# A change to a kernel

A Trainium2 kernel in raw Bass. Each change is traced through the code before it is run; then its result is given, and at the end why.

## The inputs

From the reference program:

~~~python
kernel_name = 'mk_seq_preln_d1_jaxref_r4_8b9ab8'
~~~

The reference program's inputs, by name, type and shape:

~~~text
L0_attn_x: float32 [2, 1024, 512]
L0_attn_Wq: float32 [512, 64]
L0_attn_Wk: float32 [512, 64]
L0_attn_Wv: float32 [512, 128]
L0_attn_Wo: float32 [128, 512]
L0_attn_Wb: float32 [512, 64]
L0_attn_bb: float32 [64]
L0_attn_Wd: float32 [512, 64]
L0_attn_bd: float32 [64]
L0_ffn_w1: float32 [1408, 512]
L0_ffn_w2: float32 [1408, 512]
L0_ffn_w3: float32 [512, 1408]
~~~

## The kernel

This version passes the check below. Parts that the changes do not touch are left out, as marked.

~~~python
import concourse.bass as bass
from concourse import mybir
from contextlib import ExitStack
class Steps:
    def __init__(self):
        self.n = 0
    def next(self):
        self.n += 1
        return self.n
def build_gated_delta_ternary_ffn(nc, x, Wq, Wk, Wv, Wo, Wb, bb, Wd, bd, w1, w2, w3, out):
    f32, f16, u32 = mybir.dt.float32, mybir.dt.float16, mybir.dt.uint32
    ALU, ACT, AX = mybir.AluOpType, mybir.ActivationFunctionType, mybir.AxisListType
    B, T, D = x.shape
    K, V, H = Wq.shape[1], Wv.shape[1], w1.shape[0]
    P = 128
    C = T // P
    DT, HT = D // P, H // P
    G = C // 2
    NL = 7
    FRONT = C - 2
    LN_EPS, Q_EPS = 1e-5, 1e-8
    WN = HT * D
    QU = 4
    SL = WN // QU
    XS = 2048.0
    HS = 64.0
    QS = 3
# ... lines 28 to 33 left out
    with ctx:
        def sb(name, shape, dt=f32):
            return ctx.enter_context(nc.sbuf_tensor(name, shape, dt))
        def pb(name, dt=f32, n=512):
            return ctx.enter_context(nc.psum_tensor(name, [P, n], dt))
        def sem(name):
            return ctx.enter_context(nc.semaphore(name))
        x_sb = sb("x_sb", [P, B, C, D])
        XT = DT * 512
        w_nat = sb("w_nat", [P, 3 * WN + XT])
        nat = [w_nat[:, at:at + WN] for at in (0, WN + XT, 2 * WN + XT)]
# ... lines 45 to 49 left out
        bias = sb("bias", [P, 2])
        store = sb("store", [P, C, 6 * P])
        X = sb("X", [P, NL, 2 * P])
        tot = sb("tot", [P, 2, P])
        tmk = sb("tmk", [P, 2, 2 * 2 * P])
        xn = sb("xn", [P, B, D])
        xn2 = sb("xn2", [P, B, D])
        xs = sb("xs", [P, B, 2, D], f16)
        xnT = sb("xnT", [P, 2, DT, B, P])
        stats, stats2 = sb("stats", [P, B, 6]), sb("stats2", [P, B, 6])
        mv, mv2 = sb("mv", [P, B, 2]), sb("mv2", [P, B, 2])
        ve, rs0, rs1 = sb("ve", [P, B]), sb("rs0", [P, B]), sb("rs1", [P, B])
        rs, rs2 = sb("rs", [P, B]), sb("rs2", [P, B])
        rconst = sb("rconst", [P, 6, B])
        idle = sb("idle", [P, 4 * C])
        ident = sb("ident", [P, P])
        ones = sb("ones", [P, P])
        mask = sb("mask", [P, NL, P // 2])
        sc = sb("sc", [P, B, P])
        abs_part = sb("abs_part", [P, 3, QU])
        abs_sum = sb("abs_sum", [P, 3])
        thr = sb("thr", [P, 2, 3])
        under = sb("under", [P, 3, D], f16)
        q12, q3 = sb("q12", [P, QS, 2, D], f16), sb("q3", [P, QS, D], f16)
        GT = sb("GT", [P, P])
        S = sb("S", [P, V])
        oT = sb("oT", [P, B, P])
# ... lines 77 to 102 left out
        consts = sem("consts")
        resid_ready = sem("resid_ready")
        pool_steps, dve_steps, act_steps = sem("pool_steps"), sem("dve_steps"), sem("act_steps")
        stats_ready, rstd_ready, xn_ready = sem("stats_ready"), sem("rstd_ready"), sem("xn_ready")
        tile_T = sem("tile_T")
        xnT0_ready, xnT1_ready = sem("xnT0_ready"), sem("xnT1_ready")
        proj_done, v_done, v_stored = sem("proj_done"), sem("v_done"), sem("v_stored")
# ... lines 110 to 118 left out
        scores_ready, gt_ready, o_done = sem("scores_ready"), sem("gt_ready"), sem("o_done")
        state_ready, oT_ready, attn_done = sem("state_ready"), sem("oT_ready"), sem("attn_done")
        stats2_ready, rstd2_ready, xn2_ready = sem("stats2_ready"), sem("rstd2_ready"), sem("xn2_ready")
        xhi_ready, xlo_ready, xT_in = sem("xhi_ready"), sem("xlo_ready"), sem("xT_in")
        gate_done, up_done = sem("gate_done"), sem("up_done")
        sig_ready, hid_ready, hi_ready, lo_ready = (sem("sig_ready"), sem("hid_ready"), sem("hi_ready"),
                                                    sem("lo_ready"))
        down_done, y_ready, y_stored = sem("down_done"), sem("y_ready"), sem("y_stored")
        def kept(c, a, b):
            return store[:, c, a * P:b * P]
# ... lines 129 to 132 left out
        def F(c, l):
            return FG(c, l)[:, 0:P]
        def Gk(c, l):
            return FG(c, l)[:, P:2 * P]
        def half(b):
            return slice(b * K, (b + 1) * K)
        def second(ap, l):
            return ap.rearrange("p (n two h) -> p n two h", two=2, h=2 ** l)[:, :, 1, :]
        def level(ap, l):
            return ap.rearrange("p (n h) -> p n h", h=2 ** l)
# ... lines 143 to 151 left out
        def scratch(c):
            return scratch_front if c < FRONT else scratch_tail[c - FRONT]
        def turned(c):
            return (xnT if c < FRONT else xnT_tail)[:, c % 2, :, :, :]
        def t_bank(c, b):
            return bank[b] if c < FRONT else pd
        def z_bank(c):
            return bank[2] if c < FRONT else pd
        def wo_bank(c, b):
            return bank[b] if c < 2 else pab[b]
        UNITS = HT + DT
        PE_AFTER = {"levels": (2, 8), "o": (4, 10), "wo": (5, 11)}
        DVE_AFTER = {"chain0": (0, 6), "chain1": (1, 7), "masks": (2, 8), "state": (4, 10),
                     "norm2": (5, 11), "apply": (6, 12), "xlo": (7, 13)}
        ACT_AFTER = {"gt": (2, 8), "oT": (4, 10), "xhi": (7, 13)}
        TAIL_G = 1
        PE_TAIL = {"turn0": (5, 9), "turn1": (6, 10), "z": (7, 11), "v": (8, 12)}
        ACT_TAIL = {"turned0": (6, 10), "zcopy": (8, 12), "exps": (11, 12)}
        DVE_TAIL = {"mean_var": (2, 5), "norm": (3, 8), "turned1": (7, 11), "gates": (12, 13),
                    "vcopy": (8, 12)}
        W12_AT = {u: (u + 4,) for u in range(HT - 4)}
        W3_AT = {3: (0,), 4: (1,), 5: (2,), 6: (3,), 7: (4, 5), 8: (6, 7), 9: (8, 9), 10: (10,)}
        def stages(after, u):
            return [(s, k) for s in after for k in range(2) if after[s][k] == u]
        def tile(c, b):
            return x_sb[:, b, c, :]
        def xT_tile(c, b):
            at = 2 * (c % 2) + b
            return xT[:, c // 2, :, :, at * P:(at + 1) * P].rearrange("p s t n -> p (s t) n")
        def tiles(ap):
            return ap.rearrange("p (t n) -> p t n", t=DT)
        carried = Steps()
        def carry_wait():
            n = carried.next()
            nc.vector.memset(idle[:, n - 1:n], 0.0)
        block = ctx.enter_context(nc.Block())
        @block.sync
        def _(sp_):
            def load_x(c):
                for b in range(B):
                    sp_.dma_start(x_sb[:, b, c, :], x_v[:, b, c, :]).then_inc(x_in[c], 16)
# ... lines 193 to 220 left out
            load_w(2, 1)
            sp_.dma_start(wo[:, :], Wo).then_inc(wo_in, 16)
            load_x(6)
            load_x(7)
            def turn_x(c):
                for b in range(B):
                    sp_.wait_ge(xlo_ready, B * c + b + 1)
                    sp_.dma_start_transpose(xT_tile(c, b), xs[:, b, :, :].rearrange("p s n -> p (s n)")
                                            ).then_inc(xT_in, 16)
            def turn_w12(j):
                sp_.wait_ge(quantised12, j + 1)
                sp_.dma_start_transpose(w12T[:, :, j * P:(j + 1) * P],
                                        q12[:, j % QS, :, :].rearrange("p a n -> p (a n)")
                                        ).then_inc(w12_in[j % QS], 16)
            def turn_w3(j):
                sp_.wait_ge(quantised3, j + 1)
                sp_.dma_start_transpose(w3T[:, j, :].rearrange("p (t n) -> p t n", t=DT), q3[:, j % QS, :]
                                        ).then_inc(w3_in[j % QS], 16)
            def store_y(g, m):
                sp_.wait_ge(y_ready, 4 * g + m + 1)
                sp_.dma_start(out_v[:, m % 2, 2 * g + m // 2, :],
                              x_sb[:, m % 2, 2 * g + m // 2, :]).then_inc(y_stored, 16)
            turn_x(0)
            turn_w12(0)
            turn_x(1)
            for j in range(1, 4):
                turn_w12(j)
            for g in range(G):
                for u in range(UNITS):
                    if g == 0:
# ... lines 251 to 258 left out
                    if u >= HT:
                        store_y(g, u - HT)
            sp_.wait_ge(y_stored, 16 * 4 * G)
        @block.gpsimd
        def _(pool):
            st = Steps()
            def link(ins):
                ins.then_inc(pool_steps, 1)
                pool.wait_ge(pool_steps, st.next())
            nc.gpsimd.memset(ones[:, :], 1.0)
            for n, value in enumerate((LN_EPS, -0.5, -0.5, 1.5, -0.5 * XS, 1.5 * XS)):
                nc.gpsimd.memset(rconst[:, n, :], value)
            nc.gpsimd.memset(tmk[:, :, :], 1.0)
            nc.gpsimd.memset(sc[:, :, :], 0.0)
            nc.gpsimd.memset(S[:, :], 0.0)
            link(nc.gpsimd.memset(ident[:, :], 0.0))
            nc.gpsimd.affine_select(out=ident[:, :], in_=ident[:, :], compare_op=ALU.not_equal,
                                    fill=1.0, base=0, pattern=[[-1, P]], channel_multiplier=1
                                    ).then_inc(consts, 1)
            def make_masks(levels):
                for l in levels:
                    h, n = 2 ** l, P // 2 ** (l + 1)
                    m = level(mask[:, l, :], l)
                    link(nc.gpsimd.affine_select(out=m, in_=level(ones[:, 0:P // 2], l),
                                                     compare_op=ALU.is_ge, fill=0.0, base=0,
                                                     pattern=[[-2 * h, n], [0, h]], channel_multiplier=1))
                    nc.gpsimd.affine_select(out=m, in_=m, compare_op=ALU.is_gt, fill=0.0, base=h,
                                            pattern=[[2 * h, n], [0, h]], channel_multiplier=-1)
            def rstd(mv, rs, scale, out_sem):
                k = 2 if scale == 1.0 else 4
                def op(out, a, b, alu):
                    return nc.gpsimd.tensor_tensor(out[:, :], a, b, alu)
                link(op(ve, mv[:, :, 1], rconst[:, 0, :], ALU.add))
                link(op(rs0, ve[:, :], rconst[:, 1, :], ALU.pow))
                link(op(rs1, rs0[:, :], rs0[:, :], ALU.mult))
                link(op(rs1, rs1[:, :], ve[:, :], ALU.mult))
                link(op(rs1, rs1[:, :], rconst[:, k, :], ALU.mult))
                link(op(rs1, rs1[:, :], rconst[:, k + 1, :], ALU.add))
                op(rs, rs1[:, :], rs0[:, :], ALU.mult).then_inc(out_sem, 1)
            def norm(c):
                pool.wait_ge(stats_ready, c + 1)
                if c > 0:
                    pool.wait_ge(xn_ready, c)
                rstd(mv, rs, 1.0, rstd_ready)
            def gates(c):
                s = scratch(c)
                pool.wait_ge(z_ready, c + 1)
                pool.wait_ge(u_ready, c + 1)
                nc.gpsimd.tensor_tensor(s.sp[:, 0, :], s.u_1, s.e_d, ALU.subtract)
                link(nc.gpsimd.tensor_tensor(s.sp[:, 1, :], s.z_pos, s.z_ln, ALU.add))
                link(nc.gpsimd.tensor_tensor(s.sp[:, 1, :], s.sp[:, 1, :], s.sp[:, 0, :], ALU.subtract))
                nc.gpsimd.tensor_tensor(kept(c, 2, 3), s.sp[:, 1, :], s.zkd[:, 0, :], ALU.mult)
                nc.gpsimd.tensor_copy(kept(c, 0, 1), s.zqb[:, 0, :])
                pool.wait_ge(beta_ready, c + 1)
                nc.gpsimd.tensor_tensor(kept(c, 1, 2), s.zqb[:, 0, :], kept(c, 3, 4),
                                        ALU.mult).then_inc(stored, 1)
            def fetch(c):
                pool.wait_ge(beta_ready, c + 1)
                if c > 1:
                    pool.wait_ge(state_ready, c - 1)
                for l in range(NL):
                    t = (kept(c, 3, 4) if l == 0 else tot_of(c, l)).rearrange("p (n two) -> p n two", two=2)
                    m = factors(c, l).rearrange("p (a n two) -> p a n two", a=2, two=2)
                    prod = nc.gpsimd.tensor_tensor(tot_of(c, l + 1), t[:, :, 0], t[:, :, 1], ALU.mult)
                    if l < NL - 1:
                        prod.then_inc(pool_steps, 1)
                    nc.gpsimd.tensor_copy(m[:, 0, :, 1], t[:, :, 0])
                    turn = nc.gpsimd.tensor_copy(m[:, 1, :, 0], t[:, :, 1])
                    if l < NL - 1:
                        pool.wait_ge(pool_steps, st.next())
                turn.then_inc(factors_ready, 1)
            def norm2(c):
                pool.wait_ge(stats2_ready, c + 1)
                if c > 0:
                    pool.wait_ge(xn2_ready, c)
                rstd(mv2, rs2, XS, rstd2_ready)
            make_masks(range(4, NL))
            norm(0)
            make_masks(range(2, 4))
            norm(1)
            make_masks(range(2))
            for c in range(FRONT):
                if c + 2 < FRONT:
                    norm(c + 2)
                if c in (1, 2):
                    fetch(c - 1)
                if c == FRONT - 1:
                    norm2(0)
                gates(c)
            norm2(1)
            def low(n):
                pool.wait_ge(hi_ready, n)
                nc.gpsimd.tensor_tensor(hid[:, 1, n - 1, :], hid32[:, (n - 1) % 2, :], hid[:, 0, n - 1, :],
                                        ALU.subtract).then_inc(lo_ready, 1)
            for u in range(UNITS):
                if 1 <= u <= HT:
                    low(u)
                if u in (0, 3):
                    fetch(2 + u // 3)
                if u in (6, 12):
                    norm2(1 + u // 6)
            for g in range(1, G - 1):
                fetch(2 * g + 2)
                if g == TAIL_G:
                    norm(FRONT)
                norm2(2 * g + 2)
                fetch(2 * g + 3)
                if g == TAIL_G:
                    norm(FRONT + 1)
                    norm2(2 * g + 3)
                    gates(FRONT)
                    gates(FRONT + 1)
                else:
                    norm2(2 * g + 3)
        @block.scalar
        def _(act):
            st = Steps()
            def link(ins):
                ins.then_inc(act_steps, 1)
                act.wait_ge(act_steps, st.next())
            nc.scalar.preload_act_table_set("natural_log_exp_and_others")
            def evacuate_T(c):
                act.wait_ge(tile_T, 2 * c + 1)
                if c > 1:
                    act.wait_ge(v_done, c - 1)
                nc.scalar.activation(turned(c)[:, :, 0, :], tiles(t_bank(c, 0)[:, :]), ACT.Copy
                                     ).then_inc(xnT0_ready, 1)
            def zcopy(c):
                s = scratch(c)
                if 0 < c < FRONT:
                    act.wait_ge(stored, c)
                act.wait_ge(proj_done, c + 1)
                z = z_bank(c)[:, :].rearrange("p (a b n) -> p a b n", a=2, b=B)
                for b in range(B):
                    nc.scalar.activation(s.zqb[half(b), :, :], z[0:K, :, b, :], ACT.Copy)
                    copied = nc.scalar.activation(s.zkd[half(b), :, :], z[K:2 * K, :, b, :], ACT.Copy)
                copied.then_inc(z_copied, 1)
            def exps(c):
                s = scratch(c)
                act.wait_ge(z_copied, c + 1)
                nc.scalar.activation(s.z_abs, s.zkd[:, 1, :], ACT.Abs, bias=bias[:, 1:2])
                nc.scalar.activation(s.z_pos, s.zkd[:, 1, :], ACT.Relu, bias=bias[:, 1:2])
                link(nc.scalar.activation(s.e_b, s.zqb[:, 1, :], ACT.Exp, scale=-1.0, bias=bias[:, 0:1]))
                link(nc.scalar.activation(s.e_d, s.z_abs, ACT.Exp, scale=-1.0))
                nc.scalar.activation(s.z_ln, s.e_d, ACT.Ln, bias=ones[:, 0:1]).then_inc(z_ready, 1)
            def absum(i):
                n, q = i // QU, i % QU
                act.wait_ge(w_in[n][q // 2], 16)
                if i > 1:
                    act.wait_ge(abs_done, i - 1)
                nc.scalar.activation(abs_out[:, i % 2, :], nat[n][:, q * SL:(q + 1) * SL], ACT.Abs,
                                     accum_out=abs_part[:, n, q:q + 1]).then_inc(abs_done, 1)
            def attn(s, c):
                if s == "gt":
                    act.wait_ge(levels_done, c + 1)
                    nc.scalar.activation(GT[:, :], gt_at, ACT.Copy).then_inc(gt_ready, 1)
                if s == "oT":
                    act.wait_ge(o_done, c + 1)
                    if c > 0:
                        act.wait_ge(attn_done, c)
                    nc.scalar.activation(oT[:, :, :], oc[:, :].rearrange("p (b n) -> p b n", b=B)[:, :, 0:P],
                                         ACT.Copy).then_inc(oT_ready, 1)
                if s == "xhi":
                    act.wait_ge(xn2_ready, c + 1)
                    if c > 0:
                        act.wait_ge(xT_in, 16 * B * c)
                    for b in range(B):
                        nc.scalar.activation(xs[:, b, 0, :], xn2[:, b, :], ACT.Copy).then_inc(xhi_ready, 1)
            ABS_AT = {0: (0,), 1: (1, 2), 2: (3, 4, 5), 3: (6, 7, 8), 4: (9, 10, 11)}
            act.wait_ge(consts, 1)
            evacuate_T(0)
            act.wait_ge(bias_in, 64)
            link(nc.scalar.activation(bias[:, 0:1], bias[:, 0:1], ACT.Copy, scale=-1.0))
            for c in range(FRONT):
                if c + 1 < FRONT:
                    evacuate_T(c + 1)
                if c == 3:
                    attn("gt", 0)
                if c == 4:
                    attn("gt", 1)
                if c == 5:
                    attn("xhi", 0)
                zcopy(c)
                exps(c)
                if c == 3:
                    attn("oT", 0)
                if c == 4:
                    attn("oT", 1)
                for i in ABS_AT.get(c, ()):
                    absum(i)
            attn("xhi", 1)
            def tail(s, c):
                if s == "turned0":
                    evacuate_T(c)
                if s == "zcopy":
                    zcopy(c)
                if s == "exps":
                    exps(c)
# ... lines 457 to 479 left out
        def _(dve):
            st = Steps()
            def link(ins):
                ins.then_inc(dve_steps, 1)
                dve.wait_ge(dve_steps, st.next())
            def statistics(c, stats, mv, out_sem):
                carry_wait()
                for b in range(B):
                    done = nc.vector.bn_stats(stats[:, b, :], tile(c, b))
                link(done)
                carry_wait()
                for b in range(B):
                    done = nc.vector.bn_aggr(mv[:, b, :], stats[:, b, :])
                done.then_inc(out_sem, 1)
            def normalise(c, xn, mv, rs, out_sem):
                for b in range(B):
                    done = nc.vector.tensor_scalar(xn[:, b, :], tile(c, b), mv[:, b, 0:1], rs[:, b:b + 1],
                                                   ALU.subtract, ALU.mult)
                done.then_inc(out_sem, 1)
            def mean_var(c):
                dve.wait_ge(x_in[c], 32)
                if c > 0:
                    dve.wait_ge(xn_ready, c)
                statistics(c, stats, mv, stats_ready)
            def apply(c):
                dve.wait_ge(rstd_ready, c + 1)
                if c > 0:
                    dve.wait_ge(tile_T, 2 * c)
                normalise(c, xn, mv, rs, xn_ready)
            def evacuate_T(c):
                dve.wait_ge(tile_T, 2 * c + 2)
                if c > 1:
                    dve.wait_ge(v_done, c - 1)
                nc.vector.tensor_copy(turned(c)[:, :, 1, :], tiles(t_bank(c, 1)[:, :])).then_inc(xnT1_ready, 1)
            def vcopy(c):
                dve.wait_ge(v_done, c + 1)
                nc.vector.tensor_copy(kept(c, 4, 6), pd[:, 0:B * V]).then_inc(v_stored, 1)
            def gates(c):
                s = scratch(c)
                dve.wait_ge(z_ready, c + 1)
                nc.vector.tensor_scalar(s.u_1, s.e_d, 1.0, -1.0, ALU.add, ALU.add).then_inc(u_ready, 1)
                link(nc.vector.tensor_scalar(s.e_b, s.e_b, 1.0, None, ALU.add))
                nc.vector.reciprocal(kept(c, 3, 4), s.e_b).then_inc(beta_ready, 1)
            def sum_up():
                dve.wait_ge(abs_done, 3 * QU)
                nc.vector.tensor_reduce(abs_sum[:, :], abs_part[:, :, :], AX.X, ALU.add).then_inc(abs_summed, 1)
            def thresholds():
                dve.wait_ge(sums_spread, 1)
                link(nc.vector.tensor_scalar(thr[:, 0, :], pd[:, 0:3], 0.5 / (H * D), 0.5 * Q_EPS,
                                             ALU.mult, ALU.add))
                nc.vector.tensor_scalar(thr[:, 1, :], thr[:, 0, :], -1.0, None, ALU.mult).then_inc(thr_ready, 1)
                dve.wait_ge(thr_ready, 1)
            def quantise12(j):
                if j > 0:
                    dve.wait_ge(quantised12, j)
                for n in range(2):
                    low = nc.vector.tensor_scalar(under[:, n, :], nat[n][:, j * D:(j + 1) * D],
                                                  thr[:, 1, n:n + 1], None, ALU.is_lt)
                link(low)
                if j >= QS:
                    dve.wait_ge(w12_in[j % QS], 16 * (j // QS))
                for n in range(2):
                    high = nc.vector.scalar_tensor_tensor(q12[:, j % QS, n, :], nat[n][:, j * D:(j + 1) * D],
                                                          thr[:, 0, n:n + 1], under[:, n, :],
                                                          ALU.is_gt, ALU.subtract)
                high.then_inc(quantised12, 1)
            def quantise3(j):
                piece = nat[2].rearrange("p (t r) -> p t r", t=DT)[:, :, j * P:(j + 1) * P]
                if j > 0:
                    dve.wait_ge(quantised3, j)
                link(nc.vector.tensor_scalar(tiles(under[:, 2, :]), piece, thr[:, 1, 2:3], None, ALU.is_lt))
                if j >= QS:
                    dve.wait_ge(w3_in[j % QS], 16 * (j // QS))
                nc.vector.scalar_tensor_tensor(tiles(q3[:, j % QS, :]), piece, thr[:, 0, 2:3],
                                               tiles(under[:, 2, :]), ALU.is_gt,
                                               ALU.subtract).then_inc(quantised3, 1)
            def chain(c, levels):
                for l in levels:
# ... lines 558 to 566 left out
            def attn(s, c):
                if s == "chain0":
                    dve.wait_ge(factors_ready, c + 1)
                    dve.wait_ge(stored, c + 1)
                    if c > 1:
                        dve.wait_ge(o_done, c)
                    chain(c, range(0, 4))
                if s == "chain1":
                    chain(c, range(4, NL))
                if s == "masks":
                    dve.wait_ge(levels_done, c + 1)
                    if c > 0:
                        dve.wait_ge(o_done, c)
                    scores = lev[:, :].rearrange("p (b n) -> p b n", b=B)
                    for l in range(NL):
                        n, h = P // 2 ** (l + 1), 2 ** l
                        link(nc.vector.copy_predicated(
                            sc[:, :, :].rearrange("p b (n two h) -> p b n two h", two=2, h=h)[:, :, :, 1, :],
                            level(mask[:, l, :], l).unsqueeze(1).broadcast_to([P, B, n, h]).bitcast(u32),
                            scores[:, :, l * K:(l + 1) * K].rearrange("p b (n h) -> p b n h", h=h)))
                    dve.wait_ge(gt_ready, c + 1)
                    nc.vector.copy_predicated(
                        sc[:, :, :], ident[:, :].unsqueeze(1).broadcast_to([P, B, P]).bitcast(u32),
                        oc[:, :].rearrange("p (b n) -> p b n", b=B)[:, :, 0:P]).then_inc(scores_ready, 1)
                if s == "state":
                    dve.wait_ge(o_done, c + 1)
                    for b in range(B):
                        done = nc.vector.scalar_tensor_tensor(
                            S[half(b), :], S[half(b), :], tot_of(c, NL)[half(b), :], upd_at[half(b), :],
                            ALU.mult, ALU.add)
                    done.then_inc(state_ready, 1)
                if s == "norm2":
                    dve.wait_ge(attn_done, c + 1)
                    for b in range(B):
                        done = nc.vector.tensor_tensor(tile(c, b), tile(c, b), wo_bank(c, b)[:, :], ALU.add)
                    done.then_inc(resid_ready, 1)
                    dve.wait_ge(resid_ready, c + 1)
                    if c > 0:
                        dve.wait_ge(xn2_ready, c)
                    statistics(c, stats2, mv2, stats2_ready)
                if s == "apply":
                    dve.wait_ge(rstd2_ready, c + 1)
                    if c > 0:
                        dve.wait_ge(xhi_ready, B * c)
                        dve.wait_ge(xlo_ready, B * c)
                    normalise(c, xn2, mv2, rs2, xn2_ready)
                if s == "xlo":
                    if c > 0:
                        dve.wait_ge(xT_in, 16 * B * c)
                    for b in range(B):
                        dve.wait_ge(xhi_ready, B * c + b + 1)
                        nc.vector.tensor_tensor(xs[:, b, 1, :], xn2[:, b, :], xs[:, b, 0, :],
                                                ALU.subtract).then_inc(xlo_ready, 1)
            def tail(s, c):
                if s == "mean_var":
                    mean_var(c)
                if s == "norm":
                    apply(c)
                if s == "turned1":
                    evacuate_T(c)
                if s == "vcopy":
                    vcopy(c)
                if s == "gates":
                    gates(c)
            mean_var(0)
            apply(0)
            mean_var(1)
            evacuate_T(0)
            apply(1)
            for c in range(FRONT):
                if c + 1 < FRONT:
                    evacuate_T(c + 1)
                if c + 2 < FRONT:
                    mean_var(c + 2)
                if c == 2:
                    attn("chain0", 0)
                    attn("chain1", 0)
                if c == 3:
                    attn("masks", 0)
                if c == 4:
                    attn("state", 0)
                    attn("masks", 1)
                    attn("norm2", 0)
                if c == 5:
                    attn("state", 1)
                    attn("apply", 0)
                    attn("xlo", 0)
                if c + 2 < FRONT:
                    apply(c + 2)
                if c == 3:
                    attn("chain0", 1)
                    attn("chain1", 1)
                if c == FRONT - 1:
                    sum_up()
                    attn("norm2", 1)
                    thresholds()
                    quantise12(0)
                vcopy(c)
                gates(c)
            attn("apply", 1)
            attn("xlo", 1)
            for j in range(1, 4):
                quantise12(j)
            def group(g):
                for u in range(UNITS):
                    if u < HT:
# ... lines 673 to 704 left out
        def _(pe):
            pe.wait_ge(consts, 1)
            def transposes(c, b):
                pe.wait_ge(xn_ready, c + 1)
                if c < FRONT:
                    if c > 0:
                        pe.wait_ge((xnT0_ready, xnT1_ready)[b], c)
                elif b == 0:
                    pe.wait_ge(v_stored, c)
                else:
                    pe.wait_ge(xnT0_ready, c + 1)
                for t in range(DT):
                    done = nc.tensor.transpose(t_bank(c, b)[:, t * P:(t + 1) * P], xn[:, b, t * P:(t + 1) * P],
                                               ident[:, :])
                done.then_inc(tile_T, 1)
            def project_z(c):
                pe.wait_ge(xnT0_ready, c + 1)
# ... lines 722 to 788 left out
            def tail(s, c):
                if s == "turn0":
                    transposes(c, 0)
                if s == "turn1":
                    transposes(c, 1)
                if s == "z":
                    project_z(c)
                if s == "v":
                    project_v(c)
# ... lines 798 to 876 left out
_INS = ['L0_attn_x', 'L0_attn_Wq', 'L0_attn_Wk', 'L0_attn_Wv', 'L0_attn_Wo', 'L0_attn_Wb', 'L0_attn_bb',
        'L0_attn_Wd', 'L0_attn_bd', 'L0_ffn_w1', 'L0_ffn_w2', 'L0_ffn_w3']
def kernel(**inputs):
# ... lines 880 to 886 left out
    for name in _INS:
        a = _np.ascontiguousarray(inputs[name])
        arrays[f"in_{name}_dram"] = a
        args.append(nc.dram_tensor(f"in_{name}_dram", a.shape, _mybir.dt.from_np(a.dtype),
                                   kind="ExternalInput").ap())
    x = inputs['L0_attn_x']
    out = nc.dram_tensor("out_0_dram", x.shape, _mybir.dt.float32, kind="ExternalOutput").ap()
# ... lines 894 to 897 left out
~~~

## The check

Each version is built for the chip and then run in the instruction-level simulator with its race detector on. The run must end, and the outputs must be finite and agree with the reference within bounds. A version can fail by a data race, a semaphore race, a deadlock, NaN or inf, wrong values, a read of memory that it has not written, or a refusal by the build. The simulator fills memory that was never written with NaN and refuses most reads of bytes that still belong to an earlier tile.

## Change 1, to the kernel above

~~~diff
--- before.py
+++ after.py
@@ -52,15 +52,15 @@
         X = sb("X", [P, NL, 2 * P])
         tot = sb("tot", [P, 2, P])
         tmk = sb("tmk", [P, 2, 2 * 2 * P])
-        xn = sb("xn", [P, B, D])
+        xn = sb("xn", [P, 2, B, D])
         xn2 = sb("xn2", [P, B, D])
         xs = sb("xs", [P, B, 2, D], f16)
         xnT = sb("xnT", [P, 2, DT, B, P])
-        stats, stats2 = sb("stats", [P, B, 6]), sb("stats2", [P, B, 6])
-        mv, mv2 = sb("mv", [P, B, 2]), sb("mv2", [P, B, 2])
-        ve, rs0, rs1 = sb("ve", [P, B]), sb("rs0", [P, B]), sb("rs1", [P, B])
-        rs, rs2 = sb("rs", [P, B]), sb("rs2", [P, B])
-        rconst = sb("rconst", [P, 6, B])
+        stats, stats2 = sb("stats", [P, C, B, 6]), sb("stats2", [P, C, B, 6])
+        mv, mv2 = sb("mv", [P, C, B, 2]), sb("mv2", [P, C, B, 2])
+        rs0, rs1 = sb("rs0", [P, 2 * C, B]), sb("rs1", [P, 2 * C, 2, B])
+        rs, rs2 = sb("rs", [P, C, B]), sb("rs2", [P, C, B])
+        shift, ve, rconst = sb("shift", [P, C]), sb("ve", [P, 2 * C, B]), sb("rconst", [P, 2, B])
         idle = sb("idle", [P, 4 * C])
         ident = sb("ident", [P, P])
         ones = sb("ones", [P, P])
@@ -69,8 +69,10 @@
         abs_part = sb("abs_part", [P, 3, QU])
         abs_sum = sb("abs_sum", [P, 3])
         thr = sb("thr", [P, 2, 3])
-        under = sb("under", [P, 3, D], f16)
-        q12, q3 = sb("q12", [P, QS, 2, D], f16), sb("q3", [P, QS, D], f16)
+        under12 = sb("under12", [P, 2, D], f16)
+        q12 = sb("q12", [P, QS, 2, D], f16)
+        spare = xn[:, 0, :, :].rearrange("p b d -> p (b d)").bitcast(f16).rearrange("p (s d) -> p s d", d=D)
+        q3, under3 = spare[:, 0:QS, :], spare[:, QS, :]
         GT = sb("GT", [P, P])
         S = sb("S", [P, V])
         oT = sb("oT", [P, B, P])
@@ -103,7 +105,8 @@
         consts = sem("consts")
         resid_ready = sem("resid_ready")
         pool_steps, dve_steps, act_steps = sem("pool_steps"), sem("dve_steps"), sem("act_steps")
-        stats_ready, rstd_ready, xn_ready = sem("stats_ready"), sem("rstd_ready"), sem("xn_ready")
+        stats_ready, rstd_ready = sem("stats_ready"), sem("rstd_ready")
+        xn0_ready, xn1_ready = sem("xn0_ready"), sem("xn1_ready")
         tile_T = sem("tile_T")
         xnT0_ready, xnT1_ready = sem("xnT0_ready"), sem("xnT1_ready")
         proj_done, v_done, v_stored = sem("proj_done"), sem("v_done"), sem("v_stored")
@@ -119,7 +122,8 @@
         scores_ready, gt_ready, o_done = sem("scores_ready"), sem("gt_ready"), sem("o_done")
         state_ready, oT_ready, attn_done = sem("state_ready"), sem("oT_ready"), sem("attn_done")
         stats2_ready, rstd2_ready, xn2_ready = sem("stats2_ready"), sem("rstd2_ready"), sem("xn2_ready")
-        xhi_ready, xlo_ready, xT_in = sem("xhi_ready"), sem("xlo_ready"), sem("xT_in")
+        xhi_ready, xlo0_ready, xlo1_ready, xT_in = (sem("xhi_ready"), sem("xlo0_ready"), sem("xlo1_ready"),
+                                                    sem("xT_in"))
         gate_done, up_done = sem("gate_done"), sem("up_done")
         sig_ready, hid_ready, hi_ready, lo_ready = (sem("sig_ready"), sem("hid_ready"), sem("hi_ready"),
                                                     sem("lo_ready"))
@@ -164,10 +168,11 @@
         DVE_AFTER = {"chain0": (0, 6), "chain1": (1, 7), "masks": (2, 8), "state": (4, 10),
                      "norm2": (5, 11), "apply": (6, 12), "xlo": (7, 13)}
         ACT_AFTER = {"gt": (2, 8), "oT": (4, 10), "xhi": (7, 13)}
+        POOL_AFTER = {"fetch": (0, 3), "norm2": (6, 12), "xlo": (7, 13)}
         TAIL_G = 1
         PE_TAIL = {"turn0": (5, 9), "turn1": (6, 10), "z": (7, 11), "v": (8, 12)}
-        ACT_TAIL = {"turned0": (6, 10), "zcopy": (8, 12), "exps": (11, 12)}
-        DVE_TAIL = {"mean_var": (2, 5), "norm": (3, 8), "turned1": (7, 11), "gates": (12, 13),
+        ACT_TAIL = {"norm0": (4, 5), "turned0": (6, 10), "zcopy": (8, 12), "exps": (11, 12)}
+        DVE_TAIL = {"mean_var": (2, 3), "turned1": (7, 11), "gates": (12, 13),
                     "vcopy": (8, 12)}
         W12_AT = {u: (u + 4,) for u in range(HT - 4)}
         W3_AT = {3: (0,), 4: (1,), 5: (2,), 6: (3,), 7: (4, 5), 8: (6, 7), 9: (8, 9), 10: (10,)}
@@ -224,7 +229,7 @@
             load_x(7)
             def turn_x(c):
                 for b in range(B):
-                    sp_.wait_ge(xlo_ready, B * c + b + 1)
+                    sp_.wait_ge((xlo0_ready, xlo1_ready)[b], c + 1)
                     sp_.dma_start_transpose(xT_tile(c, b), xs[:, b, :, :].rearrange("p s n -> p (s n)")
                                             ).then_inc(xT_in, 16)
             def turn_w12(j):
@@ -242,9 +247,10 @@
                               x_sb[:, m % 2, 2 * g + m // 2, :]).then_inc(y_stored, 16)
             turn_x(0)
             turn_w12(0)
+            turn_w12(1)
             turn_x(1)
-            for j in range(1, 4):
-                turn_w12(j)
+            turn_w12(2)
+            turn_w12(3)
             for g in range(G):
                 for u in range(UNITS):
                     if g == 0:
@@ -266,8 +272,8 @@
                 ins.then_inc(pool_steps, 1)
                 pool.wait_ge(pool_steps, st.next())
             nc.gpsimd.memset(ones[:, :], 1.0)
-            for n, value in enumerate((LN_EPS, -0.5, -0.5, 1.5, -0.5 * XS, 1.5 * XS)):
-                nc.gpsimd.memset(rconst[:, n, :], value)
+            nc.gpsimd.memset(rconst[:, 0, :], LN_EPS)
+            nc.gpsimd.memset(rconst[:, 1, :], -0.5)
             nc.gpsimd.memset(tmk[:, :, :], 1.0)
             nc.gpsimd.memset(sc[:, :, :], 0.0)
             nc.gpsimd.memset(S[:, :], 0.0)
@@ -284,22 +290,25 @@
                                                      pattern=[[-2 * h, n], [0, h]], channel_multiplier=1))
                     nc.gpsimd.affine_select(out=m, in_=m, compare_op=ALU.is_gt, fill=0.0, base=h,
                                             pattern=[[2 * h, n], [0, h]], channel_multiplier=-1)
-            def rstd(mv, rs, scale, out_sem):
-                k = 2 if scale == 1.0 else 4
-                def op(out, a, b, alu):
-                    return nc.gpsimd.tensor_tensor(out[:, :], a, b, alu)
-                link(op(ve, mv[:, :, 1], rconst[:, 0, :], ALU.add))
-                link(op(rs0, ve[:, :], rconst[:, 1, :], ALU.pow))
-                link(op(rs1, rs0[:, :], rs0[:, :], ALU.mult))
-                link(op(rs1, rs1[:, :], ve[:, :], ALU.mult))
-                link(op(rs1, rs1[:, :], rconst[:, k, :], ALU.mult))
-                link(op(rs1, rs1[:, :], rconst[:, k + 1, :], ALU.add))
-                op(rs, rs1[:, :], rs0[:, :], ALU.mult).then_inc(out_sem, 1)
+            def rstd(c, n, mv, rs, scale, after=None):
+                var = mv[:, c, :, 1]
+                link(nc.gpsimd.tensor_tensor(ve[:, n, :], var, rconst[:, 0, :], ALU.add))
+                link(nc.gpsimd.tensor_tensor(rs0[:, n, :], ve[:, n, :], rconst[:, 1, :], ALU.pow))
+                link(nc.gpsimd.tensor_tensor(rs1[:, n, 0, :], rs0[:, n, :], rs0[:, n, :], ALU.mult))
+                link(nc.gpsimd.tensor_tensor(rs1[:, n, 1, :], rs1[:, n, 0, :], ve[:, n, :], ALU.mult))
+                link(nc.gpsimd.tensor_scalar(rs1[:, n, 0, :], rs1[:, n, 1, :], -0.5 * scale, 1.5 * scale,
+                                             ALU.mult, ALU.add))
+                return nc.gpsimd.tensor_tensor(rs[:, c, :], rs1[:, n, 0, :], rs0[:, n, :], ALU.mult)
             def norm(c):
                 pool.wait_ge(stats_ready, c + 1)
-                if c > 0:
-                    pool.wait_ge(xn_ready, c)
-                rstd(mv, rs, 1.0, rstd_ready)
+                link(rstd(c, c, mv, rs, 1.0))
+                nc.gpsimd.tensor_scalar(shift[:, c:c + 1], mv[:, c, 0, 0:1], rs[:, c, 0:1], -1.0,
+                                        ALU.mult, ALU.mult).then_inc(rstd_ready, 1)
+            def apply(c):
+                if c > 1:
+                    pool.wait_ge(tile_T, 2 * c - 2)
+                nc.gpsimd.tensor_scalar(xn[:, c % 2, 1, :], tile(c, 1), mv[:, c, 1, 0:1], rs[:, c, 1:2],
+                                        ALU.subtract, ALU.mult).then_inc(xn1_ready, 1)
             def gates(c):
                 s = scratch(c)
                 pool.wait_ge(z_ready, c + 1)
@@ -329,47 +338,68 @@
                 turn.then_inc(factors_ready, 1)
             def norm2(c):
                 pool.wait_ge(stats2_ready, c + 1)
+                rstd(c, C + c, mv2, rs2, XS).then_inc(rstd2_ready, 1)
+            def attn(s, c):
+                if s == "fetch":
+                    fetch(c)
+                if s == "norm2":
+                    norm2(c)
+                if s == "xlo":
+                    xlo(c)
+            def xlo(c):
                 if c > 0:
-                    pool.wait_ge(xn2_ready, c)
-                rstd(mv2, rs2, XS, rstd2_ready)
-            make_masks(range(4, NL))
-            norm(0)
-            make_masks(range(2, 4))
-            norm(1)
-            make_masks(range(2))
-            for c in range(FRONT):
-                if c + 2 < FRONT:
-                    norm(c + 2)
-                if c in (1, 2):
-                    fetch(c - 1)
-                if c == FRONT - 1:
-                    norm2(0)
-                gates(c)
-            norm2(1)
+                    pool.wait_ge(xT_in, 16 * B * c)
+                pool.wait_ge(xhi_ready, B * c + 1)
+                nc.gpsimd.tensor_tensor(xs[:, 0, 1, :], xn2[:, 0, :], xs[:, 0, 0, :],
+                                        ALU.subtract).then_inc(xlo0_ready, 1)
             def low(n):
                 pool.wait_ge(hi_ready, n)
                 nc.gpsimd.tensor_tensor(hid[:, 1, n - 1, :], hid32[:, (n - 1) % 2, :], hid[:, 0, n - 1, :],
                                         ALU.subtract).then_inc(lo_ready, 1)
+            make_masks(range(5, NL))
+            norm(0)
+            apply(0)
+            make_masks(range(3, 5))
+            norm(1)
+            apply(1)
+            make_masks(range(3))
+            norm(2)
+            apply(2)
+            gates(0)
+            norm(3)
+            apply(3)
+            fetch(0)
+            gates(1)
+            norm(4)
+            apply(4)
+            fetch(1)
+            gates(2)
+            norm(5)
+            apply(5)
+            gates(3)
+            gates(4)
+            norm2(0)
+            xlo(0)
+            gates(5)
+            norm2(1)
+            xlo(1)
             for u in range(UNITS):
                 if 1 <= u <= HT:
                     low(u)
-                if u in (0, 3):
-                    fetch(2 + u // 3)
-                if u in (6, 12):
-                    norm2(1 + u // 6)
+                for s, k in stages(POOL_AFTER, u):
+                    attn(s, 2 + k)
             for g in range(1, G - 1):
-                fetch(2 * g + 2)
+                for s, k in (("fetch", 0), ("norm2", 0), ("xlo", 0), ("fetch", 1)):
+                    attn(s, 2 * g + 2 + k)
+                    if g == TAIL_G and s == "fetch":
+                        norm(FRONT + k)
+                        apply(FRONT + k)
+                norm2(2 * g + 3)
                 if g == TAIL_G:
-                    norm(FRONT)
-                norm2(2 * g + 2)
-                fetch(2 * g + 3)
+                    gates(FRONT)
+                xlo(2 * g + 3)
                 if g == TAIL_G:
-                    norm(FRONT + 1)
-                    norm2(2 * g + 3)
-                    gates(FRONT)
                     gates(FRONT + 1)
-                else:
-                    norm2(2 * g + 3)
         @block.scalar
         def _(act):
             st = Steps()
@@ -383,6 +413,12 @@
                     act.wait_ge(v_done, c - 1)
                 nc.scalar.activation(turned(c)[:, :, 0, :], tiles(t_bank(c, 0)[:, :]), ACT.Copy
                                      ).then_inc(xnT0_ready, 1)
+            def apply(c):
+                act.wait_ge(rstd_ready, c + 1)
+                if c > 1:
+                    act.wait_ge(tile_T, 2 * c - 3)
+                nc.scalar.activation(xn[:, c % 2, 0, :], tile(c, 0), ACT.Identity, scale=rs[:, c, 0:1],
+                                     bias=shift[:, c:c + 1]).then_inc(xn0_ready, 1)
             def zcopy(c):
                 s = scratch(c)
                 if 0 < c < FRONT:
@@ -419,35 +455,59 @@
                     nc.scalar.activation(oT[:, :, :], oc[:, :].rearrange("p (b n) -> p b n", b=B)[:, :, 0:P],
                                          ACT.Copy).then_inc(oT_ready, 1)
                 if s == "xhi":
-                    act.wait_ge(xn2_ready, c + 1)
                     if c > 0:
                         act.wait_ge(xT_in, 16 * B * c)
                     for b in range(B):
+                        act.wait_ge(xn2_ready, B * c + b + 1)
                         nc.scalar.activation(xs[:, b, 0, :], xn2[:, b, :], ACT.Copy).then_inc(xhi_ready, 1)
-            ABS_AT = {0: (0,), 1: (1, 2), 2: (3, 4, 5), 3: (6, 7, 8), 4: (9, 10, 11)}
             act.wait_ge(consts, 1)
-            evacuate_T(0)
+            apply(0)
             act.wait_ge(bias_in, 64)
             link(nc.scalar.activation(bias[:, 0:1], bias[:, 0:1], ACT.Copy, scale=-1.0))
-            for c in range(FRONT):
-                if c + 1 < FRONT:
-                    evacuate_T(c + 1)
-                if c == 3:
-                    attn("gt", 0)
-                if c == 4:
-                    attn("gt", 1)
-                if c == 5:
-                    attn("xhi", 0)
-                zcopy(c)
-                exps(c)
-                if c == 3:
-                    attn("oT", 0)
-                if c == 4:
-                    attn("oT", 1)
-                for i in ABS_AT.get(c, ()):
-                    absum(i)
+            evacuate_T(0)
+            apply(1)
+            evacuate_T(1)
+            absum(0)
+            apply(2)
+            zcopy(0)
+            evacuate_T(2)
+            exps(0)
+            absum(1)
+            absum(2)
+            apply(3)
+            zcopy(1)
+            evacuate_T(3)
+            exps(1)
+            absum(3)
+            absum(4)
+            absum(5)
+            apply(4)
+            zcopy(2)
+            evacuate_T(4)
+            exps(2)
+            attn("gt", 0)
+            absum(6)
+            absum(7)
+            apply(5)
+            zcopy(3)
+            evacuate_T(5)
+            attn("oT", 0)
+            exps(3)
+            absum(8)
+            absum(9)
+            attn("gt", 1)
+            zcopy(4)
+            attn("oT", 1)
+            exps(4)
+            absum(10)
+            absum(11)
+            attn("xhi", 0)
+            zcopy(5)
+            exps(5)
             attn("xhi", 1)
             def tail(s, c):
+                if s == "norm0":
+                    apply(c)
                 if s == "turned0":
                     evacuate_T(c)
                 if s == "zcopy":
@@ -485,27 +545,15 @@
             def statistics(c, stats, mv, out_sem):
                 carry_wait()
                 for b in range(B):
-                    done = nc.vector.bn_stats(stats[:, b, :], tile(c, b))
+                    done = nc.vector.bn_stats(stats[:, c, b, :], tile(c, b))
                 link(done)
                 carry_wait()
                 for b in range(B):
-                    done = nc.vector.bn_aggr(mv[:, b, :], stats[:, b, :])
-                done.then_inc(out_sem, 1)
-            def normalise(c, xn, mv, rs, out_sem):
-                for b in range(B):
-                    done = nc.vector.tensor_scalar(xn[:, b, :], tile(c, b), mv[:, b, 0:1], rs[:, b:b + 1],
-                                                   ALU.subtract, ALU.mult)
+                    done = nc.vector.bn_aggr(mv[:, c, b, :], stats[:, c, b, :])
                 done.then_inc(out_sem, 1)
             def mean_var(c):
                 dve.wait_ge(x_in[c], 32)
-                if c > 0:
-                    dve.wait_ge(xn_ready, c)
                 statistics(c, stats, mv, stats_ready)
-            def apply(c):
-                dve.wait_ge(rstd_ready, c + 1)
-                if c > 0:
-                    dve.wait_ge(tile_T, 2 * c)
-                normalise(c, xn, mv, rs, xn_ready)
             def evacuate_T(c):
                 dve.wait_ge(tile_T, 2 * c + 2)
                 if c > 1:
@@ -533,25 +581,25 @@
                 if j > 0:
                     dve.wait_ge(quantised12, j)
                 for n in range(2):
-                    low = nc.vector.tensor_scalar(under[:, n, :], nat[n][:, j * D:(j + 1) * D],
+                    low = nc.vector.tensor_scalar(under12[:, n, :], nat[n][:, j * D:(j + 1) * D],
                                                   thr[:, 1, n:n + 1], None, ALU.is_lt)
                 link(low)
                 if j >= QS:
                     dve.wait_ge(w12_in[j % QS], 16 * (j // QS))
                 for n in range(2):
                     high = nc.vector.scalar_tensor_tensor(q12[:, j % QS, n, :], nat[n][:, j * D:(j + 1) * D],
-                                                          thr[:, 0, n:n + 1], under[:, n, :],
+                                                          thr[:, 0, n:n + 1], under12[:, n, :],
                                                           ALU.is_gt, ALU.subtract)
                 high.then_inc(quantised12, 1)
             def quantise3(j):
                 piece = nat[2].rearrange("p (t r) -> p t r", t=DT)[:, :, j * P:(j + 1) * P]
                 if j > 0:
                     dve.wait_ge(quantised3, j)
-                link(nc.vector.tensor_scalar(tiles(under[:, 2, :]), piece, thr[:, 1, 2:3], None, ALU.is_lt))
+                link(nc.vector.tensor_scalar(tiles(under3), piece, thr[:, 1, 2:3], None, ALU.is_lt))
                 if j >= QS:
                     dve.wait_ge(w3_in[j % QS], 16 * (j // QS))
                 nc.vector.scalar_tensor_tensor(tiles(q3[:, j % QS, :]), piece, thr[:, 0, 2:3],
-                                               tiles(under[:, 2, :]), ALU.is_gt,
+                                               tiles(under3), ALU.is_gt,
                                                ALU.subtract).then_inc(quantised3, 1)
             def chain(c, levels):
                 for l in levels:
@@ -601,27 +649,25 @@
                         done = nc.vector.tensor_tensor(tile(c, b), tile(c, b), wo_bank(c, b)[:, :], ALU.add)
                     done.then_inc(resid_ready, 1)
                     dve.wait_ge(resid_ready, c + 1)
-                    if c > 0:
-                        dve.wait_ge(xn2_ready, c)
                     statistics(c, stats2, mv2, stats2_ready)
                 if s == "apply":
                     dve.wait_ge(rstd2_ready, c + 1)
                     if c > 0:
                         dve.wait_ge(xhi_ready, B * c)
-                        dve.wait_ge(xlo_ready, B * c)
-                    normalise(c, xn2, mv2, rs2, xn2_ready)
+                        dve.wait_ge(xlo0_ready, c)
+                        dve.wait_ge(xlo1_ready, c)
+                    for b in range(B):
+                        nc.vector.tensor_scalar(xn2[:, b, :], tile(c, b), mv2[:, c, b, 0:1], rs2[:, c, b:b + 1],
+                                                ALU.subtract, ALU.mult).then_inc(xn2_ready, 1)
                 if s == "xlo":
                     if c > 0:
                         dve.wait_ge(xT_in, 16 * B * c)
-                    for b in range(B):
-                        dve.wait_ge(xhi_ready, B * c + b + 1)
-                        nc.vector.tensor_tensor(xs[:, b, 1, :], xn2[:, b, :], xs[:, b, 0, :],
-                                                ALU.subtract).then_inc(xlo_ready, 1)
+                    dve.wait_ge(xhi_ready, B * c + 2)
+                    nc.vector.tensor_tensor(xs[:, 1, 1, :], xn2[:, 1, :], xs[:, 1, 0, :],
+                                            ALU.subtract).then_inc(xlo1_ready, 1)
             def tail(s, c):
                 if s == "mean_var":
                     mean_var(c)
-                if s == "norm":
-                    apply(c)
                 if s == "turned1":
                     evacuate_T(c)
                 if s == "vcopy":
@@ -629,44 +675,49 @@
                 if s == "gates":
                     gates(c)
             mean_var(0)
-            apply(0)
             mean_var(1)
             evacuate_T(0)
-            apply(1)
-            for c in range(FRONT):
-                if c + 1 < FRONT:
-                    evacuate_T(c + 1)
-                if c + 2 < FRONT:
-                    mean_var(c + 2)
-                if c == 2:
-                    attn("chain0", 0)
-                    attn("chain1", 0)
-                if c == 3:
-                    attn("masks", 0)
-                if c == 4:
-                    attn("state", 0)
-                    attn("masks", 1)
-                    attn("norm2", 0)
-                if c == 5:
-                    attn("state", 1)
-                    attn("apply", 0)
-                    attn("xlo", 0)
-                if c + 2 < FRONT:
-                    apply(c + 2)
-                if c == 3:
-                    attn("chain0", 1)
-                    attn("chain1", 1)
-                if c == FRONT - 1:
-                    sum_up()
-                    attn("norm2", 1)
-                    thresholds()
-                    quantise12(0)
-                vcopy(c)
-                gates(c)
+            evacuate_T(1)
+            mean_var(2)
+            vcopy(0)
+            evacuate_T(2)
+            gates(0)
+            mean_var(3)
+            vcopy(1)
+            evacuate_T(3)
+            gates(1)
+            mean_var(4)
+            attn("chain0", 0)
+            attn("chain1", 0)
+            vcopy(2)
+            evacuate_T(4)
+            gates(2)
+            mean_var(5)
+            attn("masks", 0)
+            attn("chain0", 1)
+            attn("chain1", 1)
+            vcopy(3)
+            evacuate_T(5)
+            attn("state", 0)
+            gates(3)
+            attn("norm2", 0)
+            attn("masks", 1)
+            vcopy(4)
+            attn("state", 1)
+            gates(4)
+            sum_up()
+            attn("apply", 0)
+            thresholds()
+            attn("xlo", 0)
+            attn("norm2", 1)
+            quantise12(0)
+            vcopy(5)
+            gates(5)
             attn("apply", 1)
+            quantise12(1)
             attn("xlo", 1)
-            for j in range(1, 4):
-                quantise12(j)
+            quantise12(2)
+            quantise12(3)
             def group(g):
                 for u in range(UNITS):
                     if u < HT:
@@ -705,7 +756,7 @@
         def _(pe):
             pe.wait_ge(consts, 1)
             def transposes(c, b):
-                pe.wait_ge(xn_ready, c + 1)
+                pe.wait_ge((xn0_ready, xn1_ready)[b], c + 1)
                 if c < FRONT:
                     if c > 0:
                         pe.wait_ge((xnT0_ready, xnT1_ready)[b], c)
@@ -714,7 +765,7 @@
                 else:
                     pe.wait_ge(xnT0_ready, c + 1)
                 for t in range(DT):
-                    done = nc.tensor.transpose(t_bank(c, b)[:, t * P:(t + 1) * P], xn[:, b, t * P:(t + 1) * P],
+                    done = nc.tensor.transpose(t_bank(c, b)[:, t * P:(t + 1) * P], xn[:, c % 2, b, t * P:(t + 1) * P],
                                                ident[:, :])
                 done.then_inc(tile_T, 1)
             def project_z(c):
~~~

### Trace

1. The hunks, in order.
- Allocations: `xn` gains a two-slot axis. `stats`, `mv`, `rs`, `ve`, `rs0` and `rs1` get a slot per chunk, `shift` is new and `rconst` shrinks. `under` becomes `under12`; `q3` and `under3` become fp16 views of `xn[:, 0]`.
- Semaphores: `xn_ready` splits into `xn0_ready`/`xn1_ready`, and `xlo_ready` into `xlo0_ready`/`xlo1_ready`.
- Tables: `POOL_AFTER` is new, ACT gets `"norm0": (4, 5)`, and DVE `mean_var` becomes (2, 3) without `norm`.
- SP: `turn_x` waits on the split semaphores, and `turn_w12(1)` moves before `turn_x(1)`.
- Pool: new `rstd`, `norm`, `apply` (b=1) and `xlo` (b=0), with front, group-0 and later-group orders rewritten.
- ACT: new `apply` (b=0), a per-b wait in `xhi`, an unrolled front, and `norm0` in the tail.
- DVE: `normalise`/`apply` removed, `xlo` only for b=1, an unrolled front.
- PE: `transposes` waits on `(xn0_ready, xn1_ready)[b]` and reads `xn[:, c % 2, b, ...]`.

2. Sizes. `FRONT` goes with six front chunks (applies 0 to 5), so C=8, G=4, B=2. `W3_AT` names pieces 0 to 10, which suggests HT=11; with D=512, UNITS=15. `xn[:, 0]` then holds 2*512 fp32 = 2048 fp16 = 4*512, exactly `QS`=3 slots plus one for `under3`. `xn` adds 4096 bytes while `under` and `q3` give back 1024+3072; the statistics add about 1.5 KB. The whole total cannot be formed from the printed lines.

3. Is the new arithmetic legal? `rs1` slot 1 holds rs0²·ve, and slot 0 becomes `-0.5*scale` times that plus `1.5*scale`: the same Newton step. `shift` = mean·rs·(-1), so ACT gives x·rs − mean·rs. ACT `Identity` takes `[P,1]` scale and bias. The Trainium skill (ScalarE: Activation LUTs) says per-partition pointer operands are allowed and cheap functions such as identity are in every set. Pool touches only SBUF here. Each Pool dependency passes through `link`, including rs before `shift` and before Pool's `apply`. Closed.

4. Are the `xn` slots reused safely? `transposes(c-2, 0)` brings `tile_T` to 2(c-2)+1 = 2c-3, ACT's wait. The b=1 transposes bring it to 2c-2, Pool's wait. At c=2 these are 1 and 2; at c=7, 11 and 12. Closed by `act.wait_ge(tile_T, 2 * c - 3)` and `pool.wait_ge(tile_T, 2 * c - 2)`.

5. Does `q3` overwrite a live `xn[:, 0]`? `quantise3` belongs to the `W3_AT` work, units 3 onward. DVE has by then passed `evacuate_T(5)`, which waits for `tile_T` 12, beyond chunk 4's 10. That side closes. The other side is chunk 6 writing slot 0 while a w3 transposing DMA could still read it. DVE's `mean_var(6)` in group 1 follows group 0's output adds, which need down products over w3T. The waits for `w3_in` and `down_done` are left out, so this stays likely ordered, not shown.

6. Do `xs` and `xn2` survive the split of `xlo`? Pool `xlo(c)` waits for `xT_in` 32c and `xhi_ready` 2c+1; DVE `xlo(c)` waits for 2c+2. DVE `apply(c)` waits for `xhi_ready` 2c, `xlo0_ready` c and `xlo1_ready` c before rewriting `xn2`. ACT waits `xn2_ready` 2c+b+1, so Pool's read of `xn2` is ordered through `xhi_ready`. SP waits for both low halves, one per DMA, and each DMA's high half precedes the low. Closed.

7. Does the front order cycle? ACT keeps E0, E1, Z0, E2, Z1 (E for `evacuate_T`, Z for `zcopy`). Z4 needs `stored` 4, from Pool `gates(3)`; that needs DVE `gates(3)`, after `state 0`, whose o_done comes before ACT's `oT 0` copy. Z5 needs Pool `gates(4)` and DVE `gates(4)` after `state 1`, with ACT's `gt 1`, `oT 1` and `exps(4)` already issued. `xhi 0` needs DVE `apply 0`, which needs Pool `norm2(0)` after `gates(4)`, and `sum_up` needs `abs_done` 12, issued before `xhi 0`. On SP, `turn_w12(1)` needs `quantise12(1)`, which DVE issues before `xlo 1`. No cycle in the printed lines; the PE front order is left out.

8. Group 0 on Pool: `POOL_AFTER` places `fetch`, `norm2`, `xlo` at (0,3), (6,12), (7,13). `xlo(2)` at unit 7 waits for `xhi_ready` 5, which ACT's `xhi` at unit 7 gives. `low(7)` precedes it. No ACT wait on a later Pool item is seen there.

9. Group 1 on Pool, expanded from `for s, k in (("fetch", 0), ("norm2", 0), ("xlo", 0), ("fetch", 1))` with g=1: fetch(4), norm(6), apply(6), norm2(4), xlo(4), fetch(5), norm(7), apply(7), norm2(5), gates(6), xlo(5), gates(7). `rstd_ready` gets 7 from norm(6) and 8 only from norm(7), which follows xlo(4).

10. What does ACT do in group 1? `stages` matches a table's k-th unit, and `"norm0": (4, 5)` puts apply(6) at unit 4 and apply(7) at unit 5. `"xhi": (7, 13)` puts xhi(4) at unit 7. The loop that dispatches them is left out, but `stages` is printed and `turned0` (6, 10) against PE `turn0` (5, 9) fits this reading.
- ACT unit 4: apply(6) waits for `rstd_ready` 7. DVE `mean_var(6)` at unit 2 and Pool norm(6) serve it.
- ACT unit 5: apply(7) runs `act.wait_ge(rstd_ready, c + 1)`, which is 8.

11. Can Pool reach norm(7) while ACT stands at unit 5? norm2(4) needs `stats2_ready` 5, from DVE's `norm2` at unit 5, which may come. Next, xlo(4) runs `pool.wait_ge(xhi_ready, B * c + 1)`, which is 9. Count `xhi_ready`: two each for chunks 0 and 1 in the front and chunks 2 and 3 in group 0 gives 8. The ninth is xhi(4), at ACT unit 7, behind apply(7) on the same in-order queue. So ACT waits for Pool's norm(7), Pool waits at xlo(4) for ACT's xhi(4), and neither moves. Nothing else increments `rstd_ready` or `xhi_ready` in the printed code.

12. Was there such a cycle before? Earlier Pool never waited on `xhi_ready`: norm(7) followed norm2(4) and fetch(5) only, and chunk 7's normalisation was DVE's at unit 8. The new Pool `xlo` and the ACT stage at unit 5 together create it.

13. Weighing: step 5's tail ordering is at most possible, and no value fault was found. The cycle of step 11 holds on every schedule, since both waits sit in fixed queue order and no timing frees them. The forecast is a hang in group 1, with ACT at `rstd_ready` 8 and Pool at `xhi_ready` 9. The remaining doubt is the left-out ACT dispatch loop.

Verdict before the run: it deadlocks (chance of passing: 5 in 100).

### Result

The version deadlocked.

~~~text
DeadlockException: Deadlock detected!
simulate(): machine quiescent with 41 timeline(s) still parked — deadlock:
  core 0 I-1097: parked on SemWait { wait: SyncWait { sync_type: semaphore, id: 124, ant_name: Some("rstd_ready"), wait_mode: sem_ge_imm, wait_value: Some(8), wait_reg: None }, receive_overhead_ns: 4 }
  core 0 I-153: parked on SemWait { wait: SyncWait { sync_type: semaphore, id: 163, ant_name: Some("xlo0_ready"), wait_mode: sem_ge_imm, wait_value: Some(5), wait_reg: None }, receive_overhead_ns: 0 }
  core 0 I-1931: parked on SemWait { wait: SyncWait { sync_type: semaphore, id: 168, ant_name: Some("sig_ready"), wait_mode: sem_ge_imm, wait_value: Some(18), wait_reg: None }, receive_overhead_ns: 11 }
  core 0 I-3176: parked on SemWait { wait: SyncWait { sync_type: semaphore, id: 128, ant_name: Some("xnT0_ready"), wait_mode: sem_ge_imm, wait_value: Some(7), wait_reg: None }, receive_overhead_ns: 29 }
~~~

## Trying a fix

Step 11 found this: `rstd_ready` 8 is ACT's wait for apply(7); Pool's line lies outside the excerpt shown. The other three parked waits likely follow downstream. ACT must issue xhi(4) before waiting for norm(7); moving one table entry supplies that and leaves Pool's order alone.

~~~diff
--- before.py
+++ after.py
@@ -172,5 +172,5 @@
         TAIL_G = 1
         PE_TAIL = {"turn0": (5, 9), "turn1": (6, 10), "z": (7, 11), "v": (8, 12)}
-        ACT_TAIL = {"norm0": (4, 5), "turned0": (6, 10), "zcopy": (8, 12), "exps": (11, 12)}
+        ACT_TAIL = {"norm0": (4, 8), "turned0": (6, 10), "zcopy": (8, 12), "exps": (11, 12)}
         DVE_TAIL = {"mean_var": (2, 3), "turned1": (7, 11), "gates": (12, 13),
                     "vcopy": (8, 12)}
~~~

At unit 8, apply(7) follows xhi(4) of unit 7, so Pool can finish xlo(4), fetch(5) and norm(7) before ACT needs `rstd_ready` 8. PE's turn0 for chunk 7 stays later, at unit 9. No count or space total changes. The remaining risk is a fault behind the hang: the `q3` reuse of step 5, or ordering in the left-out group loops. Both look likely sound, so passing is favoured. Chance of passing: 86 in 100.

The patched version deadlocked.

~~~text
DeadlockException: Deadlock detected!
simulate(): machine quiescent with 8 timeline(s) still parked — deadlock:
  Core 0: DVE waits for PL, PL waits for ACT, ACT waits for DVE.
  Core 0: DVE is stuck at I-1937 (EventSemaphore, just before kernel.py:607): factors_ready (Sem150) is 5 and must be >= 6. PL I-670 (TensorCopy, kernel.py:335) would add 1, but comes 22 instructions after I-641, where PL is stuck; 2 more instructions would add to it.
  Core 0: PL is stuck at I-641 (TensorTensor, kernel.py:353): xhi_ready (Sem162) is 8 and must be >= 9. ACT I-1111 (Activation, kernel.py:462) would add 1, but ACT is stuck at it; 7 more instructions would add to it.
[cut]
~~~

### A second try, on top of the first

The first patch fell short: apply(7) no longer holds ACT, but it moved the symptom and left Pool's order. Now DVE lacks `factors_ready` 6, Pool `xhi_ready` 9; ACT stands at the instruction that would give 9. The message is cut there. DVE's unit 6 takes chain0(5) before apply(4), by the table's order. chain0(5) needs fetch(5); Pool has it behind xlo(4), which needs xhi(4); xhi(4) needs `xn2_ready` 9 from apply(4). The tuple with `("xlo", 0)` before `("fetch", 1)` set this off; group 2 repeats it with chunks 6 and 7. Fetch and norm of the second chunk must precede the first chunk's xlo. That also frees `rstd_ready` 8, so the ACT table returns to (4, 5).

~~~diff
--- before.py
+++ after.py
@@ -172,5 +172,5 @@
         TAIL_G = 1
         PE_TAIL = {"turn0": (5, 9), "turn1": (6, 10), "z": (7, 11), "v": (8, 12)}
-        ACT_TAIL = {"norm0": (4, 8), "turned0": (6, 10), "zcopy": (8, 12), "exps": (11, 12)}
+        ACT_TAIL = {"norm0": (4, 5), "turned0": (6, 10), "zcopy": (8, 12), "exps": (11, 12)}
         DVE_TAIL = {"mean_var": (2, 3), "turned1": (7, 11), "gates": (12, 13),
                     "vcopy": (8, 12)}
@@ -390,5 +390,5 @@
                     attn(s, 2 + k)
             for g in range(1, G - 1):
-                for s, k in (("fetch", 0), ("norm2", 0), ("xlo", 0), ("fetch", 1)):
+                for s, k in (("fetch", 0), ("norm2", 0), ("fetch", 1), ("xlo", 0)):
                     attn(s, 2 * g + 2 + k)
                     if g == TAIL_G and s == "fetch":
~~~

fetch(5) waits for `beta_ready` 6 and `state_ready` 4, norm(7) for `stats_ready` 8; all come before unit 5 ends on DVE, which the first run had passed. Then apply(7), chain0(5), apply(4), xhi(4) and xlo(4) follow in turn. fetch(5) still follows norm2(4), as before the change. Later Pool waits, gates(6) to gates(7), show no cycle. What remains is the left-out dispatch and the `q3` reuse of step 5. Chance of passing: 88 in 100.

The patched version passed the check.

The pass confirms that Pool's order was the fault: the patch cures it, though it was not run on a chip. `xlo(4)` now queues behind `fetch(5)`, `norm(7)` and `apply(7)`. Group 2's swap was not tested alone. Try 1's "so Pool can finish xlo(4), fetch(5) and norm(7)" is false: with Pool's order left alone, `xhi(4)` waits for `apply(4)`, which stands behind `chain0(5)` and so behind `fetch(5)`. Its "ACT must issue xhi(4) before waiting for norm(7)" holds only for that order: the patched version keeps `apply(7)` at unit 5, ahead of `xhi(4)`. DVE's place in the first run, and `chain0(5)` ahead of `apply(4)` at unit 6, rested on left-out dispatch; the wait for `factors_ready` 6 in the second message supports the latter.

## Why change 1 failed

The deciding rule shows in the message of the first try's run: each engine runs its stream in order, so a signal queued behind a wait cannot help to end that wait. Step 11's cycle between ACT and Pool is real. The first try's run shows another, through DVE, that holds with `norm0` moved later: Pool may not put `xlo` of a chunk ahead of the `fetch` on which DVE's `apply` of that chunk indirectly depends.

Before the change the low half of `xs` was DVE work, and Pool had no wait on `xhi_ready` to hold back `fetch` or `norm`.

A chip would hang too; the Trainium skill (Debugging Trainium Hangs) names an unsatisfiable set of semaphore waits as a cause. That was not run.

The trace in hindsight. The forecast was right, and step 11 decided it. Step 12 errs once. In "norm(7) followed norm2(4) and fetch(5) only" it leaves out `fetch(4)` and `norm(6)`, which also came before it in that group. The trace also missed the second cycle, on which the first try still hung: it did not follow DVE's `chain0(5)`, which stands ahead of `apply(4)` at unit 6. Step 10 rested on the left-out ACT dispatch loop, and the parked `rstd_ready` 8 supports its reading. Step 2 took C and HT from indirect evidence. Step 5 left open whether chunk 6's write to `xn[:, 0]` follows the last `q3` transpose, on left-out waits; the patched version keeps that aliasing, and its pass shows no race reported, without proving the chip's order.

To carry over. When work that waits on another engine moves into an in-order stream, expand the streams of every engine on the path to the awaited signal, and check that each signal they need from that stream before that increment is issued ahead of the new wait.
